# Stage 4 routed experts: the buffers for the split down-projection weights, and the order of the steps on the three engines that feed and use them

A Trainium2 kernel in raw Bass, reviewed for correctness before it was run.

## The reference

~~~python
import numpy as np
import jax
import jax.numpy as jnp
def _softmax(x, axis=-1):
    return jax.nn.softmax(x, axis=axis)
def _gelu(x):
    return jax.nn.gelu(x, approximate=True)
def _silu(x):
    return jax.nn.silu(x)
def _sigmoid(x):
    return jax.nn.sigmoid(x)
def _layernorm(x, axis=-1, eps=1e-05):
    m = jnp.mean(x, axis=axis, keepdims=True)
    v = jnp.var(x, axis=axis, keepdims=True)
    return (x - m) / jnp.sqrt(v + eps)
def _scatter_add(tgt, idx, src, axis=0):
    return tgt.at[idx].add(src)
def _segment_sum(src, seg, n):
    return jax.ops.segment_sum(src, seg, n)
kernel_name = 'mk_seq_preln_d1_jaxref_r4_345135'
def setup_inputs(seed: int=0):
    np.random.seed(seed)
    _w = jnp.asarray
    def _L0_attn_setup():
        import jax, jax.numpy as jnp
        import numpy as np
        EPS = 1e-12
        def _ln(x, g, b):
            m = x.mean(-1, keepdims=True)
            v = x.var(-1, keepdims=True)
            return (x - m) / jnp.sqrt(v + EPS) * g + b
        def _shift(x):
            return jnp.pad(x[:, :-1], ((0, 0), (1, 0), (0, 0)))
        key = jax.random.key(seed)
        ks = jax.random.split(key, 20)
        B, T, H = (4, 512, 512)
        I = 4 * H
        f32 = jnp.float32
        def gamma(k):
            return 1.0 + 0.1 * jax.random.normal(k, (H,), f32)
        def beta(k):
            return 0.1 * jax.random.normal(k, (H,), f32)
        def w(k, i, o):
            return 0.02 * jax.random.normal(k, (i, o), f32)
        return {'x': jax.random.normal(ks[0], (B, T, H), f32), 'ln1_g': gamma(ks[1]), 'ln1_b': beta(ks[2]), 'ln2_g': gamma(ks[3]), 'ln2_b': beta(ks[4]), 'tm_g': gamma(ks[5]), 'tm_b': beta(ks[6]), 'time_decay': -(0.2 + jax.random.uniform(ks[7], (H,), f32)), 'time_first': jax.random.uniform(ks[8], (H,), f32), 'Wk': w(ks[9], H, H), 'Wv': w(ks[10], H, H), 'Wr': w(ks[11], H, H), 'Wo': w(ks[12], H, H), 'bo': jnp.zeros((H,), f32), 'cm_g': gamma(ks[13]), 'cm_b': beta(ks[14]), 'Wck': w(ks[15], H, I), 'Wcv': w(ks[16], I, H), 'Wcr': w(ks[17], H, H)}
    _L0_attn_in = _L0_attn_setup()
    def _L0_ffn_setup():
        import jax, jax.numpy as jnp
        import numpy as np
        B, S, H = (2, 512, 512)
        E, I = (32, 256)
        SI = 1024
        K = 4
        G = 4
        TKG = 2
        SCALE = 2.5
        def _relu2(v):
            r = jax.nn.relu(v)
            return r * r
        key = jax.random.key(seed)
        ks = jax.random.split(key, 7)
        w = 0.02
        return {'x': jax.random.normal(ks[0], (B, S, H), jnp.float32), 'gate_w': jax.random.normal(ks[1], (H, E), jnp.float32) * w, 'e_bias': jax.random.normal(ks[2], (E,), jnp.float32) * 0.01, 'Wu': jax.random.normal(ks[3], (E, H, I), jnp.float32) * w, 'Wd': jax.random.normal(ks[4], (E, I, H), jnp.float32) * w, 'Wsu': jax.random.normal(ks[5], (H, SI), jnp.float32) * w, 'Wsd': jax.random.normal(ks[6], (SI, H), jnp.float32) * w}
    _L0_ffn_in = _L0_ffn_setup()
    _d = {'L0_attn_x': _L0_attn_in['x'], 'L0_attn_ln1_g': _L0_attn_in['ln1_g'], 'L0_attn_ln1_b': _L0_attn_in['ln1_b'], 'L0_attn_ln2_g': _L0_attn_in['ln2_g'], 'L0_attn_ln2_b': _L0_attn_in['ln2_b'], 'L0_attn_tm_g': _L0_attn_in['tm_g'], 'L0_attn_tm_b': _L0_attn_in['tm_b'], 'L0_attn_time_decay': _L0_attn_in['time_decay'], 'L0_attn_time_first': _L0_attn_in['time_first'], 'L0_attn_Wk': _L0_attn_in['Wk'], 'L0_attn_Wv': _L0_attn_in['Wv'], 'L0_attn_Wr': _L0_attn_in['Wr'], 'L0_attn_Wo': _L0_attn_in['Wo'], 'L0_attn_bo': _L0_attn_in['bo'], 'L0_attn_cm_g': _L0_attn_in['cm_g'], 'L0_attn_cm_b': _L0_attn_in['cm_b'], 'L0_attn_Wck': _L0_attn_in['Wck'], 'L0_attn_Wcv': _L0_attn_in['Wcv'], 'L0_attn_Wcr': _L0_attn_in['Wcr'], 'L0_ffn_gate_w': _L0_ffn_in['gate_w'], 'L0_ffn_e_bias': _L0_ffn_in['e_bias'], 'L0_ffn_Wu': _L0_ffn_in['Wu'], 'L0_ffn_Wd': _L0_ffn_in['Wd'], 'L0_ffn_Wsu': _L0_ffn_in['Wsu'], 'L0_ffn_Wsd': _L0_ffn_in['Wsd']}
    _x0 = _d['L0_attn_x']
    _d['L0_attn_x'] = jax.random.normal(jax.random.fold_in(jax.random.key(seed), 1), (1, 2048, 512), dtype=_x0.dtype)
    del _x0
    return _d
def reference(L0_attn_x, L0_attn_ln1_g, L0_attn_ln1_b, L0_attn_ln2_g, L0_attn_ln2_b, L0_attn_tm_g, L0_attn_tm_b, L0_attn_time_decay, L0_attn_time_first, L0_attn_Wk, L0_attn_Wv, L0_attn_Wr, L0_attn_Wo, L0_attn_bo, L0_attn_cm_g, L0_attn_cm_b, L0_attn_Wck, L0_attn_Wcv, L0_attn_Wcr, L0_ffn_gate_w, L0_ffn_e_bias, L0_ffn_Wu, L0_ffn_Wd, L0_ffn_Wsu, L0_ffn_Wsd):
    def _L0_attn_ref(x, ln1_g, ln1_b, ln2_g, ln2_b, tm_g, tm_b, time_decay, time_first, Wk, Wv, Wr, Wo, bo, cm_g, cm_b, Wck, Wcv, Wcr):
        import jax, jax.numpy as jnp
        import numpy as np
        EPS = 1e-12
        def _ln(x, g, b):
            m = x.mean(-1, keepdims=True)
            v = x.var(-1, keepdims=True)
            return (x - m) / jnp.sqrt(v + EPS) * g + b
        def _shift(x):
            return jnp.pad(x[:, :-1], ((0, 0), (1, 0), (0, 0)))
        B, T, H = x.shape
        x1 = _ln(x, ln1_g, ln1_b)
        xln = _ln(x1, tm_g, tm_b)
        xs = _shift(xln)
        mix = xln * time_first + xs * (1.0 - time_first)
        v = xln @ Wv
        r = jax.nn.sigmoid(mix @ Wr)
        dec = jnp.exp(time_decay[None, :] * (T - 1 - jnp.arange(T))[:, None])
        vmix = jnp.einsum('bth,th->bh', v, dec)[:, None, :]
        time_out = r * (vmix @ Wo + bo)
        x2 = x + time_out
        xc = _ln(_ln(x2, ln2_g, ln2_b), cm_g, cm_b)
        xcs = _shift(xc)
        kc = jnp.square(jax.nn.relu(xcs @ Wck))
        vc = kc @ Wcv
        rc = jax.nn.sigmoid(xc @ Wcr)
        return x2 + rc * vc
    def _L0_ffn_ref(x, gate_w, e_bias, Wu, Wd, Wsu, Wsd):
        import jax, jax.numpy as jnp
        import numpy as np
        B, S, H = (2, 512, 512)
        E, I = (32, 256)
        SI = 1024
        K = 4
        G = 4
        TKG = 2
        SCALE = 2.5
        def _relu2(v):
            r = jax.nn.relu(v)
            return r * r
        orig_shape = x.shape
        h = x.reshape(-1, H)
        T = h.shape[0]
        logits = h @ gate_w
        scores = jax.nn.sigmoid(logits)
        sfc = scores + e_bias[None, :]
        per_group = sfc.reshape(T, G, E // G)
        group_scores = jnp.sum(jax.lax.top_k(per_group, 2)[0], axis=-1)
        _, gidx = jax.lax.top_k(group_scores, TKG)
        group_mask = jnp.sum(jax.nn.one_hot(gidx, G, dtype=sfc.dtype), axis=1)
        score_mask = jnp.repeat(group_mask, E // G, axis=-1)
        sfc_masked = jnp.where(score_mask > 0, sfc, 0.0)
        _, topk_idx = jax.lax.top_k(sfc_masked, K)
        topk_w = jnp.take_along_axis(scores, topk_idx, axis=1)
        topk_w = topk_w / (jnp.sum(topk_w, axis=-1, keepdims=True) + 1e-20)
        topk_w = topk_w * SCALE
        combine = jnp.zeros((T, E), scores.dtype).at[jnp.arange(T)[:, None], topk_idx].add(topk_w)
        up = jnp.einsum('th,ehi->tei', h, Wu)
        act = _relu2(up)
        routed = jnp.einsum('tei,te,eih->th', act, combine, Wd)
        shared = _relu2(h @ Wsu) @ Wsd
        out = (routed + shared).reshape(orig_shape)
        return out
    x = L0_attn_x
    x = x + _L0_attn_ref(_layernorm(x, axis=-1), L0_attn_ln1_g, L0_attn_ln1_b, L0_attn_ln2_g, L0_attn_ln2_b, L0_attn_tm_g, L0_attn_tm_b, L0_attn_time_decay, L0_attn_time_first, L0_attn_Wk, L0_attn_Wv, L0_attn_Wr, L0_attn_Wo, L0_attn_bo, L0_attn_cm_g, L0_attn_cm_b, L0_attn_Wck, L0_attn_Wcv, L0_attn_Wcr)
    x = x + _L0_ffn_ref(_layernorm(x, axis=-1), L0_ffn_gate_w, L0_ffn_e_bias, L0_ffn_Wu, L0_ffn_Wd, L0_ffn_Wsu, L0_ffn_Wsd)
    return x
_drawn_inputs = setup_inputs
def setup_inputs(seed=0):
    import zlib
    import numpy as np
    out = dict(_drawn_inputs(seed))
    spreads = {'L0_attn_bo': (0.0, 0.296)}
    factors = {'L0_attn_ln1_g': 6.438,
     'L0_attn_ln1_b': 4.013,
     'L0_attn_ln2_g': 6.96,
     'L0_attn_ln2_b': 7.138,
     'L0_attn_tm_g': 6.871,
     'L0_attn_tm_b': 3.463,
     'L0_attn_time_decay': 2.994,
     'L0_attn_time_first': 7.429,
     'L0_attn_Wr': 4.038,
     'L0_attn_cm_g': 6.785,
     'L0_attn_cm_b': 7.145,
     'L0_attn_Wcr': 4.062,
     'L0_ffn_e_bias': 25.789,
     'L0_ffn_gate_w': 4.668,
     'L0_ffn_Wu': 4.704,
     'L0_ffn_Wd': 4.264,
     'L0_ffn_Wsu': 2.911}
    for name, (base, spread) in spreads.items():
        noise = np.random.default_rng([zlib.crc32(name.encode()), seed]).standard_normal(out[name].shape)
        drawn = base * np.exp(spread * noise) if base else spread * noise
        out[name] = jnp.asarray(drawn.astype(out[name].dtype))
    for name, factor in factors.items():
        out[name] = (out[name] * factor).astype(out[name].dtype)
    return out
~~~

## The kernel before

This version passed the check below.

Parts that the change does not touch are left out, as marked.

~~~python
import concourse.bass as bass
from concourse import mybir
from contextlib import ExitStack
F = mybir.dt.float32
R = mybir.dt.float32r
HALF = mybir.dt.float16
I32 = mybir.dt.int32
U32 = mybir.dt.uint32
ALU = mybir.AluOpType
ACT = mybir.ActivationFunctionType
AX = mybir.AxisListType.X
P = 128
T, H = 2048, 512
NT = T // P
BT = 4
NB = NT // BT
BLK = BT * P
C = H // P
CI = 2048
NCI = CI // P
SI = 1024
NSI = SI // P
E, EI, TOPK, GROUPS = 32, 256, 4, 4
ROUTE_SCALE = 2.5
EPS_OUT, EPS_IN = 1e-5, 1e-12
SLOT_TILES = T * TOPK // P + E
GROUP = 12
GROUP_MUL, GROUP_SHIFT = (1 << 17) // GROUP + 1, 17
PACK = 6
OWNER_BITS = 5
assert E == 1 << OWNER_BITS and SLOT_TILES % GROUP == 0 and GROUP % 4 == 0
assert all(n * GROUP_MUL >> GROUP_SHIFT == n // GROUP and n * GROUP_MUL < 1 << 24 for n in range(SLOT_TILES))
KB = 1024
# ... lines 34 to 46 left out
def program(nc, a, out, scratch):
    ctx = ExitStack()
    sem_names = {}
    def sem(name):
        if name not in sem_names:
            sem_names[name] = ctx.enter_context(nc.semaphore(name))
        return sem_names[name]
    def at(name, shape, dt, kb):
        return nc.alloc_sbuf_tensor_at(name, shape, dt, offset=SBUF0 + int(kb * KB))
    with ctx:
# ... lines 57 to 101 left out
        vmb = at("vmb", [P, C, P], F, 160.5)
        zo = [at(f"zo{n}", [P, H], F, kb) for n, kb in enumerate((162.5, 194.5))]
        chain_f = at("chain_f", [P, 3, 12], F, 184)
        chain_i = at("chain_i", [P, 2, 12], I32, 184.25)
        tm_g, tm_b, decay, tf_g, om_g, tf_b, dsum, dwb, vm = (at(name, [P, C], F, 184.5 + n / 32) for n, name in enumerate(
            ("tm_g", "tm_b", "decay", "tf_g", "om_g", "tf_b", "dsum", "dwb", "vm")))
        r2 = at("r2", [P, NT], F, 184.8125)
        nm2 = at("nm2", [P, NT], F, 184.875)
        bns0, bns1 = (at(name, [P, 4, 6], F, 185 + n / 4) for n, name in enumerate(("bns0", "bns1")))
        bna0, bna1 = (at(name, [P, 4, 2], F, 185.125 + n / 4) for n, name in enumerate(("bna0", "bna1")))
        vring = at("vring", [P, 4, 2 * H], R, 80)
        g2b = at("g2b", [P, 4, H], F, 96)
        f1 = at("f1", [P, 2, BT, H], F, 104)
        f2 = at("f2", [P, BT, H], F, 120)
        hb = at("hb", [P, BT, H], F, 128)
        xcT = [at(f"xcT_{s}", [P, C, BLK + 1], R, 136 + 8.0625 * n) for n, s in enumerate(("hi", "lo"))]
        rc = at("rc", [P, BT, H], F, 152.5)
        ra = at("ra", [P, 2, BLK], F, 160.5)
        ksp = [at(f"ksp_{s}", [P, 2, BLK], R, 164.5 + 4 * n) for n, s in enumerate(("hi", "lo"))]
        hT = [at(f"hT_{c}", [P, 2, BLK], R, kb) for c, kb in enumerate((172.5, 176.5, 196, 186))]
        gw = [at(f"gw_{s}", [P, C, E], R, 180.5 + 0.5 * n) for n, s in enumerate(("hi", "lo"))]
        gwf = at("gwf", [P, C, E], F, 181.5)
        sgT = at("sgT", [E, BLK], F, 182)
        tmp = at("tmp", [P, BT, H], F, 186)
        scores = at("scores", [P, NT, E], F, 194)
        wsu = [at(f"wsu_{s}", [P, C, SI], R, 16 * n) for n, s in enumerate(("hi", "lo"))]
        hT3 = at("hT3", [P, 2, C, BLK], R, 96)
        wsd = [at(f"wsd_{s}", [P, NSI, H], R, 32 + 16 * n) for n, s in enumerate(("hi", "lo"))]
        hTb = at("hTb", [P, 2, 2, C, BLK], R, 64)
        so = at("so", [P, BT, H], F, 172.5)
        raw3 = [at("raw3a", [P, 2, C * 2 * P], F, 120), at("raw3b", [P, 2, C * 2 * P], F, 96)]
        big = [at(f"big{n}", [P, NT, E], F, kb) for n, kb in enumerate((186, 188, 190, 192, 196, 198))]
        cmp4 = at("cmp4", [P, E, E], HALF, 197)
        hot_p = at("hot_p", [P, 2, NT, P], HALF, 186)
        hot_q = at("hot_q", [P, 2, NT, SLOT_TILES], HALF, 152.5)
        iota_p = at("iota_p", [P, P], F, 180.5)
        iota_q = at("iota_q", [P, SLOT_TILES], F, 181)
        token = at("token", [P, NT], F, 181.375)
        four = at("four", [P, NT], F, 181.4375)
        before = at("before", [P, GROUPS, GROUPS], F, 181.5)
        top8 = at("top8", [P, NT, 8], F, 181.5625)
        ebias = at("ebias", [P, E], F, 200)
        small = at("small", [P, 8, NT * GROUPS], F, 182.1875)
        smi = at("smi", [P, 2, NT * GROUPS], I32, 184.1875)
        slot_i = at("slot_i", [P, TOPK, NT], I32, 184.6875)
        share = at("share", [P, NT, E], F, 158.5)
        ends_i = at("ends_i", [P, E], I32, 185.1875)
        owner_i = at("owner_i", [P, SLOT_TILES], I32, 185.3125)
        passes_i = at("passes_i", [P, 2], I32, 185.6875)
        rows_i = at("rows_i", [P, SLOT_TILES + GROUP], I32, 206.5)
        spare = at("spare", [P, SLOT_TILES], F, 207)
        hot_f = at("hot_f", [P, NT, SLOT_TILES], HALF, 194)
        WSLOTS = 8
        w8 = at("w8", [P, WSLOTS, C * EI + EI // P * H], F, 96)
        wu8, wd8 = w8[:, :, 0:C * EI], w8[:, :, C * EI:]
        XRING, YRING = 12, 4
        xg = [at(f"xg{n}", [P, H + E], F, 2.125 * (n % 6) + (186 if n < 6 else 80)) for n in range(XRING)]
        xT4 = at("xT4", [P, 2, C * P], F, 180.5)
        a4 = at("a4", [P, 2, EI], F, 92.75)
        aT4 = at("aT4", [P, 2, 2, EI], R, 164.5)
        yo = at("yo", [P, YRING, H], F, 172.5)
        wds = at("wds", [P, 2, 2, EI // P * H], R, 64)
        idc = at("idc", [P, GROUP], I32, 199.5)
        idy = at("idy", [P, GROUP], I32, 199.625)
        PARTS = 6
        last = [at(f"last{n}", [P, PARTS, 2 * H], F, kb) for n, kb in enumerate((112, 136))]
        rest = [at(f"rest{n}", [P, BT, H], F, kb) for n, kb in enumerate((64, 72))]
        bank = [ctx.enter_context(nc.psum_tensor(f"bank{i}", [P, 512], F)) for i in range(8)]
        block = ctx.enter_context(nc.Block())
        RSQRT_STEPS = 2 + 9
        def rsqrt_of(dve, st, v, y, half, magic, t):
            st.do(nc.vector.tensor_scalar(half, v.bitcast(I32), 1, None, ALU.logical_shift_right))
            st.sync()
            st.do(nc.vector.tensor_scalar(magic, half, -1.0, float(0x5F3759DF), ALU.mult, ALU.add))
            guess = magic.bitcast(F)
            for _ in range(3):
                st.sync()
                st.do(nc.vector.scalar_tensor_tensor(out=t, in0=guess, scalar=-0.5, in1=guess, op0=ALU.mult, op1=ALU.mult))
                st.sync()
                st.do(nc.vector.tensor_tensor(t, t, v, ALU.mult))
                st.sync()
                st.do(nc.vector.scalar_tensor_tensor(out=y, in0=t, scalar=1.5, in1=guess, op0=ALU.add, op1=ALU.mult))
                guess = y
            st.sync()
        def rsqrt(dve, st, v, y):
            rsqrt_of(dve, st, v, y, nsci[:, 0], nsci[:, 1], nsc[:, 15])
        STATS_STEPS = 2 * BT + 1
        def stats(dve, st, src, eps):
            for j in range(BT):
                st.do(nc.vector.bn_stats(bns[:, j], src[:, j]))
            st.sync(apart=True)
            for j in range(BT):
                st.do(nc.vector.bn_aggr(bna[:, j], bns[:, j]))
            st.sync()
            st.do(nc.vector.tensor_scalar(nsc[:, 1], bna[:, :, 1], eps, None, ALU.add))
            st.sync()
        SETS = ((0, 1), (2, 3, 4, 5), (6, 7, 8, 9), (10, 11, 12, 13), (14, 15))
        f1_flat = f1[:].rearrange("p a j d -> p (a j) d")
        def xt(t):
            return f1_flat[:, t] if t < 8 else xq[:, t - 8]
        TURNED = ((4, 5, 6, 7), (4, 5, 6, 7), (4, 5, 2, 3), (4, 5, 2, 3))
        def flat(m):
            return m[:].rearrange("p c n -> p (c n)")
        SPLITS = {"wr": wr, "wcr": wcr, **{f"wck{q}": [wck[0][q], wck[1][q]] for q in range(4)},
                  **{f"wcv{q}": wcv[q // 2] for q in range(4)}}
        SPLIT_ORDER = ("wr", "wcv0", "wcr", "wcv1", "wck0", "wcv2", "wck1", "wck2", "wck3", "wcv3")
        def split_count(name):
            return SPLIT_ORDER.index(name) + 1
        def raw_loaded(name):
            return ("wcv_raw", 16 * int(name[3]) + 16) if name.startswith("wcv") else (f"{name}_raw", 16)
        def act_hi(act, name):
            hi, lo = SPLITS[name]
            loaded, count = raw_loaded(name)
            act.wait_ge(sem(loaded), count)
            nc.scalar.activation(flat(hi), flat(raws[name]), ACT.Copy).then_inc(sem("whi"), 1)
        def dve_lo(dve, name):
            hi, lo = SPLITS[name]
            dve.wait_ge(sem("whi"), split_count(name))
            nc.vector.tensor_tensor(flat(lo), flat(raws[name]), flat(hi), ALU.subtract).then_inc(sem("wlo"), 1)
        def dve_params(dve, st):
            dve.wait_ge(sem("pt_in"), 16 * 4)
            st.do(nc.vector.tensor_tensor(tf_g[:], tf[:], tm_g[:], ALU.mult))
            st.do(nc.vector.tensor_tensor(tf_b[:], tf[:], tm_b[:], ALU.mult))
            st.sync()
            st.do(nc.vector.tensor_tensor(om_g[:], tm_g[:], tf_g[:], ALU.subtract))
            st.do(nc.vector.tensor_copy(xs[:, :, 0:1], tf_b[:].unsqueeze(2)))
            st.sync()
# ... lines 229 to 291 left out
        def pool_mix_lo(pool, b):
            hi, lo = mix[b % 2]
            for c in range(C):
                pool.wait_ge(sem("mixhi_in"), b * C + c + 1)
                nc.gpsimd.tensor_tensor(lo[:, c], mx[b % 2][:, c], hi[:, c], ALU.subtract).then_inc(sem("mixlo_in"), 1)
        def stage1_vector(dve):
            st = Steps(dve, sem("s1_dve"))
# ... lines 299 to 342 left out
        def act_mix_hi(act, b, c):
            hi, lo = mix[b % 2]
            act.wait_ge(sem("mix_in"), b * C + c + 1)
            nc.scalar.activation(hi[:, c], mx[b % 2][:, c], ACT.Copy).then_inc(sem("mixhi_in"), 1)
        def act_turned(act, b):
            for c in range(C):
# ... lines 349 to 361 left out
        def stage1_scalar(act):
# ... lines 363 to 418 left out
            act.wait_ge(sem("gwf_in"), 16)
            nc.scalar.activation(gw[0][:], gwf[:], ACT.Copy).then_inc(sem("gwhi"), 1)
            act_hi_xc(act, 0, first=True)
            act_gate(act, 3, 3)
# ... lines 423 to 457 left out
        def pe_gate(pe, b, *tiles):
            hilo = mix[b % 2]
            for j in tiles:
# ... lines 461 to 466 left out
                split_product(bank[6 + t % 2][:], lambda s, c: hilo[s][:, c, j * P:(j + 1) * P],
                              lambda s, c: wr[s][:, c], C).then_inc(sem("z_in"), 1)
        def pe_beta(pe):
            pe.wait_ge(sem("wv_in"), 16)
# ... lines 471 to 595 left out
        TH_AT = 3
        FRONT, TAIL = 4 * BT + 2 * (STATS_STEPS + RSQRT_STEPS) + 3 * BT, STATS_STEPS + RSQRT_STEPS
        def xx(b, j):
            return f1[:, bass.ds(b & 1, 1), j].rearrange("p a d -> p (a d)")
        def dve_front_x(dve, b, x0=tmp):
            st = Steps(dve, sem("front_dve"), b * FRONT - (0 if isinstance(b, int) and b == 0 else BT))
            wait_apart(dve, sem("x2_in"), 32 if isinstance(b, int) else 16 * b + 16)
            if not isinstance(b, int):
                wait_apart(dve, sem("ht_st"), 16 * C * (b - 1) + 16)
# ... lines 605 to 645 left out
        def dve_lo_xc(dve, b, first=False):
            for c in range(C):
                dve.wait_ge(sem("hiT_in"), b * C + c + 1)
                nc.vector.tensor_tensor(xcT[1][:, c, 1:BLK + 1], bank[TURNED[-1][c] if first else 6 + c % 2][:], xcT[0][:, c, 1:BLK + 1],
                                        ALU.subtract).then_inc(sem("loT_in"), 1)
        def dve_tail_a(dve, b):
            dve.wait_ge(sem("vc_done"), 2 + NCI * (b + 1))
# ... lines 653 to 655 left out
        def dve_tail_b(dve, b):
# ... lines 657 to 663 left out
            for j in range(BT):
                nc.vector.tensor_scalar(hb[:, j], xx(b, j), bna[:, j, 0:1], nsc[:, 2, j:j + 1],
                                        ALU.subtract, ALU.mult).then_inc(sem("h_in"), 1)
            dve.wait_ge(sem("h_in"), b * BT + BT)
            assert st.k == TAIL, (st.k, TAIL)
        def dve_lo_h(dve, b):
            for c in range(C):
                dve.wait_ge(sem("hiTH_in"), b * C + c + 1)
                nc.vector.tensor_tensor(hT[c][:, 1], bank[6 + c % 2][:], hT[c][:, 0],
                                        ALU.subtract).then_inc(sem("loTH_in"), 1)
        def stage2_vector(dve, front):
            dve.wait_ge(sem("par2_in"), 16 * 4)
# ... lines 676 to 683 left out
            dve.wait_ge(sem("gwhi"), 1)
            nc.vector.tensor_tensor(gw[1][:], gwf[:], gw[0][:], ALU.subtract).then_inc(sem("gwlo"), 1)
            for j in range(BT):
                nc.vector.tensor_tensor(xx(0, j), xx(0, j), f2[:, j], ALU.add).then_inc(sem("sum0_in"), 1)
# ... lines 688 to 707 left out
        def act_hi_xc(act, b, first=False):
# ... lines 709 to 711 left out
            else:
                for s in range(2):
                    nc.scalar.activation(xcT[s][:, :, 0:1], xcT[s][:, :, BLK:BLK + 1], ACT.Copy).then_inc(sem("carry2"), 1)
                act.wait_ge(sem("carry2"), 2 + 2 * b)
            for c in range(C):
                act.wait_ge(sem("trT_in"), b * C + c + 1)
                nc.scalar.activation(xcT[0][:, c, 1:BLK + 1], bank[TURNED[-1][c] if first else 6 + c % 2][:], ACT.Copy).then_inc(sem("hiT_in"), 1)
        def act_rc(act, b):
            act.wait_ge(sem("u_in"), b * BT + 4)
# ... lines 721 to 734 left out
        def act_inner_hi(act, n, i):
            act.wait_ge(sem("sq"), n + 1)
            act.wait_ge(sem("vc_done"), n + 1)
            nc.scalar.activation(ksp[0][:, i % 2], ra[:, i % 2], ACT.Copy).then_inc(sem("khi_in"), 1)
        def act_hi_h(act, b, c):
            act.wait_ge(sem("trH_in"), b * C + c + 1)
            act.wait_ge(sem("ht_st"), 16 * C * b + 16)
            nc.scalar.activation(hT[c][:, 0], bank[6 + c % 2][:], ACT.Copy).then_inc(sem("hiTH_in"), 1)
        def act_router_before(act, b, i):
            if i == TH_AT:
# ... lines 745 to 749 left out
        def act_router_behind(act, b, i):
# ... lines 751 to 753 left out
            if i == TH_AT + 2:
                wait_apart(act, sem("tsc_in"), b + 1)
                nc.scalar.activation(scores[:, bass.ds(b * BT, BT)].rearrange("p j e -> p (j e)"), bank[6][:, 0:BT * E],
                                     ACT.Copy).then_inc(sem("sc_in"), 1)
        EARLY = {0: "wcv2", 1: "wck1", 2: "wck2", 3: "wck3", 5: "wcv3"}
        def act_block2(act, b, first=False, last=False):
# ... lines 760 to 776 left out
        def pool_inner(pool, n, i):
            pool.wait_ge(sem("khi_in"), n + 1)
            nc.gpsimd.tensor_tensor(ksp[1][:, i % 2], ra[:, i % 2], ksp[0][:, i % 2],
                                    ALU.subtract).then_inc(sem("klo_in"), 1)
        def stage2_gpsimd(pool):
            with pool.Fori(0, NB) as b:
# ... lines 783 to 805 left out
        def pe_turn_norm(pe, b, c):
# ... lines 807 to 810 left out
            m.then_inc(sem("trH_in"), 1)
        def pe_inner(pe, b, i, n, up, down, router, rc_done=None):
            if router and i == TH_AT + 2:
                pe.wait_ge(sem("sg_in"), b + 1)
# ... lines 815 to 851 left out
        def pe_block2(pe, b, first=False, last=False):
            pe.wait_ge(sem("loT_in"), b * C + C)
            for j in range(BT):
# ... lines 855 to 858 left out
                split_product(bank[6 + j % 2][:], lambda s, c: xcT[s][:, c, 1 + j * P:1 + (j + 1) * P],
                              lambda s, c: wcr[s][:, c], C).then_inc(sem("rcp_in"), 1)
            def down(i):
                if i == 0:
                    pe.wait_ge(sem("u_in"), b * BT + 4)
# ... lines 864 to 936 left out
        def pe_block3(pe, b, router=False, between={}):
            pe.wait_ge(sem("hb_in"), 16 * b + 16)
            def down(i):
                if i == 0:
                    if b == 0:
# ... lines 942 to 975 left out
        def part3(m, which, k):
            if which == "u":
                return wsu[m][:, :, 2 * k * P:2 * (k + 1) * P], raw3[k % 2][:, 0].rearrange("p (c n) -> p c n", c=C)
            return wsd[m][:, 2 * k:2 * k + 2], raw3[k % 2][:, 1].rearrange("p (c n) -> p c n", c=2)
        def act_hi3(act, *parts):
            for which, k in parts:
                act.wait_ge(sem(f"raw3_in{k % 2}"), 32 * (k // 2) + 32)
                act.wait_ge(sem("kc_in"), N3)
                dst, src = part3(0, which, k)
                nc.scalar.activation(dst, src, ACT.Copy).then_inc(sem("w3hi"), 1)
        def lo3(engine, ops, *parts):
            for which, k in parts:
                engine.wait_ge(sem("w3hi"), ORDER3.index((which, k)) + 1)
                hi, src = part3(0, which, k)
                ops.tensor_tensor(part3(1, which, k)[0], src, hi, ALU.subtract).then_inc(sem(f"ws{which}_lo{k // 2}"), 1)
        LATE3 = {2: 4, 3: 5, 4: 6, 5: 7}
        def act_block3(act, b, router=False, last=False):
# ... lines 993 to 1000 left out
        def act_rows3(act, b, router=False):
# ... lines 1002 to 1005 left out
            for j in (2, 3, 0, 1):
                nc.scalar.activation(so[:, j], bank[j][:], ACT.Copy).then_inc(sem("sh_in"), 1)
        def stage3_scalar(act):
            act_hi3(act, *ORDER3[:4])
# ... lines 1010 to 1245 left out
            run(v.tensor_copy(filled, bank[6][:, 0:SLOT_TILES]))
            run(v.scalar_tensor_tensor(out=row, in0=filled, scalar=0.0, in1=spare[:], op0=ALU.is_equal, op1=ALU.mult))
            run(v.scalar_tensor_tensor(out=row, in0=filled, scalar=-1.0, in1=row, op0=ALU.add, op1=ALU.add))
            st.do(v.memset(rows_i[:, SLOT_TILES:], 0))
            st.sync()
            v.tensor_copy(rows_i[:, 0:SLOT_TILES], row).then_inc(sem("rows_in"), 1)
            for s in range(XRING):
                if s == 6:
                    dve.wait_ge(sem("kc_in"), N3 + 2 * NSI)
                v.memset(xg[s][:], 0.0).then_inc(sem("xg_zero"), 1)
        N4 = N3 + (NB - 1) * NSI
        def passes_of(engine):
            return engine.value_load(passes_i[0:1, 0:1], min_val=E // GROUP - 1, max_val=PASSES - 1)
        PASSES = SLOT_TILES // GROUP
        def owners(engine, g, n=GROUP):
            for k in range(n):
                if k % PACK == 0:
                    word = engine.value_load(owner_i[0:1, bass.ds(g + k, 1)], min_val=0,
                                             max_val=(1 << OWNER_BITS * PACK) - 1)
                yield k, (word >> OWNER_BITS * (k % PACK)) & E - 1
        def owners_apart(engine, g, n):
            for k in range(n):
                j = k % (PACK - 2)
                if j == 0:
                    word = engine.value_load(owner_i[0:1, bass.ds(g + k - 2, 1)], min_val=0,
                                             max_val=(1 << OWNER_BITS * PACK) - 1)
                yield k, (word >> OWNER_BITS * j) & E - 1, (word >> OWNER_BITS * (j + 2)) & E - 1
        def x_count(i, t):
            return 16 * i + 16 * (t // XRING) + 16
        def first_owners(engine, n):
            return [e for _, e in owners(engine, 0, n)]
        def slot_of(ring, e):
            return ring[:, bass.ds(e & WSLOTS - 1, 1)].rearrange("p a n -> p (a n)")
        def up3(pe, i):
            pe_inner_up(pe, N4 + i, i, wsu, lambda s, c: hT3[:, s, c], kc=6)
        def down3(pe, i):
            pe_inner_down(pe, N4 + i, i, NSI - 1, lambda s: wsd[s][:, i], to=2)
        def stage4_tensor(pe, down2):
            def tin(i, t, u):
                s = t % XRING
                pe.wait_ge(sem(f"xg_in{s}"), x_count(i, t))
                pe.wait_ge(sem("xt4"), GROUP * i + t + 1)
                for c in range(C):
                    m = nc.tensor.transpose(bank[6 + u][:, c * P:(c + 1) * P], xg[s][:, c * P:(c + 1) * P], ident[:])
                m.then_inc(sem("t4"), 1)
            def up(g, u, e):
                pe.wait_ge(sem("win"), e + 1)
                pe.wait_ge(sem("xt4"), g + 3)
                pe.wait_ge(sem("r4"), g + 1)
                for c in range(C):
                    m = nc.tensor.matmul(bank[4 + u][:, 0:EI], xT4[:, u, c * P:(c + 1) * P],
                                         slot_of(wu8[:, :, c * EI:(c + 1) * EI], e), start=c == 0, stop=c == C - 1)
                m.then_inc(sem("u4"), 1)
            def turn(g, u):
                pe.wait_ge(sem("s4"), g + 1)
                pe.wait_ge(sem("al4"), g + 1)
                for c in range(EI // P):
                    m = nc.tensor.transpose(bank[2 + u][:, c * P:(c + 1) * P], a4[:, u, c * P:(c + 1) * P], ident[:])
                m.then_inc(sem("at4"), 1)
            def down(g, u):
                pe.wait_ge(sem("al4"), g + 3)
                pe.wait_ge(sem("wl4"), g + 1)
                pe.wait_ge(sem("y4"), g + 1)
                split_product(bank[u][:], lambda s, c: aT4[:, u, s, c * P:(c + 1) * P],
                              lambda s, c: wds[:, u, s, c * H:(c + 1) * H], EI // P).then_inc(sem("d4"), 1)
            def step(i, t, e, more=True):
                g, u = GROUP * i + t, t % 2
                up(g, u, e)
                if more:
                    tin(i, t + 2, u)
                down(g - 2, u)
                turn(g - 1, 1 - u)
            down2(NSI - 2)
            pe.wait_ge(sem("owner_in"), 1)
            passes = passes_of(pe)
            early = first_owners(pe, 2)
            pe.wait_ge(sem("rows_in"), 1)
            tin(0, 0, 0)
            tin(0, 1, 1)
            down2(NSI - 1)
            pe.wait_ge(sem("kc_free"), N4 + 2)
            up(0, 0, early[0])
            tin(0, 2, 0)
            up(1, 1, early[1])
            tin(0, 3, 1)
            pe.wait_ge(sem("sh_in"), (NB - 2) * BT + 1)
            turn(0, 0)
            pe.wait_ge(sem("sh_in"), (NB - 1) * BT)
            with pe.Fori(0, PASSES - 1) as i, pe.If(i < passes):
                for k, e in owners(pe, GROUP * i + 2):
                    step(i, 2 + k, e)
            n = GROUP - 2
            for k, e in owners(pe, GROUP * passes + 2, n):
                step(passes, 2 + k, e, more=k < n - 2)
            final = GROUP * passes + GROUP - 1
            pe.wait_ge(sem("hb_in"), 16 * (NB - 1 + PIECES))
            turn(final, 1)
            up3(pe, 0)
            down(final - 1, 0)
            up3(pe, 1)
            down(final, 1)
            for i in range(2, NSI):
                up3(pe, i)
                down3(pe, i - 2)
            down3(pe, NSI - 2)
            down3(pe, NSI - 1)
        def stage4_scalar(act):
            def x_in(g, u):
                act.wait_ge(sem("t4"), g + 1)
                act.wait_ge(sem("u4"), g + 1)
                nc.scalar.activation(xT4[:, u], bank[6 + u][:], ACT.Copy).then_inc(sem("xt4"), 1)
            def relu(g, u):
                act.wait_ge(sem("u4"), g + 3)
                act.wait_ge(sem("at4"), g + 1)
                nc.scalar.activation(a4[:, u], bank[4 + u][:, 0:EI], ACT.Relu).then_inc(sem("r4"), 1)
            def a_hi(g, u):
                act.wait_ge(sem("at4"), g + 3)
                act.wait_ge(sem("d4"), g + 1)
                nc.scalar.activation(aT4[:, u, 0], bank[2 + u][:, 0:EI], ACT.Copy).then_inc(sem("ah4"), 1)
            def w_hi(g, u, e):
                act.wait_ge(sem("d4"), g + 1)
                wait_apart(act, sem("win"), e + 1)
                nc.scalar.activation(wds[:, u, 0], slot_of(wd8, e), ACT.Copy).then_inc(sem("wh4"), 1)
            def take_y(i, t, u, e, first=False):
                g = GROUP * i + t
                act.wait_ge(sem("d4"), g + 3)
                if not first:
                    act.wait_ge(sem(f"y_st{u}"), (g - u) * 8 - 8 * YRING + 16)
                nc.scalar.activation(yo[:, t % YRING], bank[u][:], ACT.Copy,
                                     scale=xg[t % XRING][:, bass.ds(H + e, 1)]).then_inc(sem("y4"), 1)
            def step(i, t, before, e, more=True, first=False):
                g, u = GROUP * i + t, t % 2
                relu(g, u)
                if more:
                    x_in(g + 2, u)
                a_hi(g - 1, 1 - u)
                take_y(i, t - 2, u, before, first)
                w_hi(g, u, e)
            act.wait_ge(sem("owner_in"), 1)
            passes = passes_of(act)
            early = first_owners(act, YRING + 2)
            act.wait_ge(sem("kc_in"), N4)
            w_hi(0, 0, early[0])
            x_in(0, 0)
            x_in(1, 1)
            w_hi(1, 1, early[1])
            act_rows3(act, NB - 2)
            relu(0, 0)
            x_in(2, 0)
            relu(1, 1)
            x_in(3, 1)
            a_hi(0, 0)
            act.wait_ge(sem("bs_st"), 16 * NB)
            for t in range(2, YRING + 2):
                step(0, t, early[t - 2], early[t], first=True)
            with act.Fori(0, PASSES - 1) as i, act.If(i < passes):
                for k, before, e in owners_apart(act, GROUP * i + YRING + 2, GROUP):
                    step(i, YRING + 2 + k, before, e)
            n = GROUP - YRING - 2
            for k, before, e in owners_apart(act, GROUP * passes + YRING + 2, n + 2):
                t = YRING + 2 + k
                if k < n:
                    step(passes, t, before, e, more=k < n - 2)
                else:
                    if k == n:
                        a_hi(GROUP * passes + GROUP - 1, 1)
                    act_inner_up(act, N4 + k - n, k - n, kc=6)
                    take_y(passes, t - 2, t % 2, before)
                    act_inner_hi(act, N4 + k - n, k - n)
        def stage4_vector(dve):
            def square4(g, u):
                dve.wait_ge(sem("r4"), g + 3)
                nc.vector.tensor_tensor(a4[:, u], a4[:, u], a4[:, u], ALU.mult).then_inc(sem("s4"), 1)
            def a_lo(g, u):
                dve.wait_ge(sem("ah4"), g + 1)
                nc.vector.tensor_tensor(aT4[:, u, 1], bank[2 + u][:, 0:EI], aT4[:, u, 0],
                                        ALU.subtract).then_inc(sem("al4"), 1)
            def w_lo(g, u, e):
                dve.wait_ge(sem("wh4"), g + 1)
                nc.vector.tensor_tensor(wds[:, u, 1], slot_of(wd8, e), wds[:, u, 0], ALU.subtract).then_inc(sem("wl4"), 1)
            def step(g, u, e):
                square4(g, u)
                a_lo(g - 1, 1 - u)
                w_lo(g, u, e)
            dve.wait_ge(sem("owner_in"), 1)
            passes = passes_of(dve)
            early = first_owners(dve, 2)
            w_lo(0, 0, early[0])
            w_lo(1, 1, early[1])
            square4(0, 0)
            square4(1, 1)
            a_lo(0, 0)
            with dve.Fori(0, PASSES - 1) as i, dve.If(i < passes):
                for k, e in owners(dve, GROUP * i + 2):
                    step(GROUP * i + 2 + k, k % 2, e)
            rest = GROUP * passes
            for k, e in owners(dve, rest + 2, GROUP - 2):
                step(rest + 2 + k, k % 2, e)
            a_lo(rest + GROUP - 1, 1)
        HALF_PASS, PIECES = GROUP // 2, 4
        def gather(pool, t, row):
            pool.indirect_dma_start(out=xg[t % XRING][:], out_offset=None, in_=h_d,
                                    in_offset=bass.IndirectOffsetOnAxis(ap=row.bitcast(U32), axis=0),
                                    bounds_check=T - 1, oob_is_err=False).then_inc(sem(f"xg_in{t % XRING}"), 16)
        def first_gathers(pool, first, n):
            if first == 0:
                pool.wait_ge(sem("rows_in"), 1)
                pool.wait_ge(sem("h_st"), 16 * NB + 16)
                pool.wait_ge(sem("share_st"), 16)
            for t in range(first, first + n):
                pool.wait_ge(sem("xg_zero"), t + 1)
                gather(pool, t, rows_i[:, t:t + 1])
        def stage4_gpsimd(pool):
            def add_rows(i, k, row):
                g = GROUP * i + k
                wait_apart(pool, sem("y4"), g + 3)
                u = k % 2
                if not isinstance(g, int) or g > 1:
                    wait_apart(pool, sem(f"y_st{u}"), (g - u) * 8)
                pool.indirect_dma_start(out=(res_d, shx_d)[u], out_offset=bass.IndirectOffsetOnAxis(ap=row.bitcast(U32), axis=0),
                                        in_=yo[:, k % YRING], in_offset=None, bounds_check=T - 1, oob_is_err=False,
                                        compute_op=ALU.add).then_inc(sem(f"y_st{u}"), 16)
            def copy_rows(tile, name, at, n, first):
                nc.gpsimd.tensor_copy(tile[:, at:at + n], rows_i[:, bass.ds(first, n)]).then_inc(sem(name), 1)
            def landed_rows(i, first):
                for s in range(first, first + HALF_PASS):
                    wait_apart(pool, sem(f"xg_in{s}"), x_count(i, s))
            def first_pass():
                for k in range(GROUP):
                    add_rows(0, k, rows_i[:, k:k + 1])
                    gather(pool, k, rows_i[:, GROUP + k:GROUP + k + 1])
# ... lines 1477 to 1480 left out
            def whole_pass(i, last=False):
                for k in range(GROUP):
                    if k in (0, HALF_PASS):
                        if not last:
                            wait_apart(pool, sem("idc_in"), 2 * i + k // HALF_PASS)
                        wait_apart(pool, sem("idy_in"), 2 * i + k // HALF_PASS)
                    if k == 3:
                        copy_rows(idy, "idy_in", HALF_PASS, HALF_PASS, GROUP * i + HALF_PASS)
                        if not last:
                            landed_rows(i, HALF_PASS)
                            copy_rows(idc, "idc_in", HALF_PASS, HALF_PASS, GROUP * i + GROUP + HALF_PASS)
                    if k == 9 and not last:
                        copy_rows(idy, "idy_in", 0, HALF_PASS, GROUP * i + GROUP)
                        landed_rows(i + 1, 0)
                        copy_rows(idc, "idc_in", 0, HALF_PASS, GROUP * i + 2 * GROUP)
                    if last and k == GROUP - 1:
                        pool_inner(pool, N4, 0)
                    add_rows(i, k, idy[:, k:k + 1])
                    if not last:
                        gather(pool, k, idc[:, k:k + 1])
            passes = passes_of(pool)
# ... lines 1502 to 1508 left out
        def stage4_sync(sp):
            sp.wait_ge(sem("owner_in"), 1)
            with sp.Fori(1, E // WSLOTS) as r:
                for s in range(WSLOTS):
                    end = sp.value_load(ends_i[0:1, bass.ds(WSLOTS * r + s - WSLOTS, 1)], min_val=1, max_val=SLOT_TILES)
                    wait_apart(sp, sem("d4"), end + 2)
                    landed(sp, 2 * r + s // 4 - 1, s % 4)
                    load(sp, WSLOTS * r + s, s)
# ... lines 1517 to 1519 left out
            for n in range(PIECES):
                wait_apart(sp, sem("d4"), end + 2 + 2 * n)
                s, c = n // 2, slice(n % 2 * 2, n % 2 * 2 + 2)
                sp.dma_start(hT3[:, s, c].bitcast(F), hT_d[NB - 1][:, s, c]).then_inc(sem("hb_in"), 16)
        part_rows = lambda m: m[0:T - BLK].rearrange("(p n r) d -> p n (r d)", p=P, n=PARTS)
        rest_rows = lambda m: m[T - BLK:T].rearrange("(j p) d -> p j d", p=P)
        def stage5_sync(sp):
            passes = passes_of(sp)
            for u, rows in enumerate((res_d, shx_d)):
                wait_apart(sp, sem(f"y_st{u}"), 8 * GROUP * passes + 8 * GROUP)
                for n in range(PARTS):
                    sp.dma_start(last[u][:, n], part_rows(rows)[:, n]).then_inc(sem(f"part_in{n}"), 16)
                sp.dma_start(rest[u][:], rest_rows(rows)).then_inc(sem(f"part_in{PARTS}"), 16)
            for n in range(PARTS):
                sp.wait_ge(sem("o5"), n + 1)
                sp.dma_start(part_rows(out[0])[:, n], last[0][:, n]).then_inc(sem("o_st"), 16)
            for j in range(BT):
                sp.wait_ge(sem("o5"), PARTS + 1 + j + 1)
                sp.dma_start(rest_rows(out[0])[:, j], rest[0][:, j]).then_inc(sem("o_st"), 16)
            sp.wait_ge(sem("o_st"), 16 * (PARTS + BT))
        def stage5_vector(dve):
# ... lines 1541 to 1543 left out
            dve.wait_ge(sem(f"part_in{PARTS}"), 16 + 32)
            nc.vector.tensor_tensor(rest[0][:], rest[0][:], rest[1][:], ALU.add).then_inc(sem("o5"), 1)
            dve.wait_ge(sem("o5"), PARTS + 1)
            for j in range(BT):
                dve.wait_ge(sem("sum3"), j + 1)
                nc.vector.tensor_tensor(rest[0][:, j], rest[0][:, j], bank[2 + j][:], ALU.add).then_inc(sem("o5"), 1)
        def stage5_scalar(act):
            for i in range(2, NSI):
# ... lines 1552 to 1589 left out
def kernel(**inputs):
# ... lines 1591 to 1596 left out
    for name, value in inputs.items():
        v = _np.ascontiguousarray(value)
        arrays[f"in_{name}"] = v
        args[name] = nc.dram_tensor(f"in_{name}", v.shape, _mybir.dt.from_np(v.dtype), kind="ExternalInput").ap()
    out = nc.dram_tensor("out", (1, T, H), _mybir.dt.float32, kind="ExternalOutput").ap()
    program(nc, args, out, lambda name, shape: nc.dram_tensor(name, shape, F).ap())
# ... lines 1603 to 1605 left out
~~~

## The change

The high half of each routed tile's down weights gets a ring of three buffers instead of two, so ScalarE can round a tile's weights while the two tiles before it are still in flight. The third buffer takes the space of `ksp_lo`, which is idle during most of stage 4; the low halves stay double-buffered. TensorE now turns tile g-1 before the down product of g-2, and ScalarE splits weights before it takes the finished rows, so that less work waits behind `d4`.

~~~diff
--- before.py
+++ after.py
@@ -159,9 +159,10 @@
         xT4 = at("xT4", [P, 2, C * P], F, 180.5)
         a4 = at("a4", [P, 2, EI], F, 92.75)
         aT4 = at("aT4", [P, 2, 2, EI], R, 164.5)
         yo = at("yo", [P, YRING, H], F, 172.5)
-        wds = at("wds", [P, 2, 2, EI // P * H], R, 64)
+        wd_hi = [at(f"wd_hi{n}", [P, EI // P * H], R, kb) for n, kb in enumerate((64, 68, 168.5))]
+        wd_lo = at("wd_lo", [P, 2, EI // P * H], R, 72)
         idc = at("idc", [P, GROUP], I32, 199.5)
         idy = at("idy", [P, GROUP], I32, 199.625)
         PARTS = 6
         last = [at(f"last{n}", [P, PARTS, 2 * H], F, kb) for n, kb in enumerate((112, 136))]
@@ -1275,8 +1276,10 @@
         def first_owners(engine, n):
             return [e for _, e in owners(engine, 0, n)]
         def slot_of(ring, e):
             return ring[:, bass.ds(e & WSLOTS - 1, 1)].rearrange("p a n -> p (a n)")
+        def wd_parts(t):
+            return wd_hi[(t + 1) % 3][:], wd_lo[:, t % 2]
         def up3(pe, i):
             pe_inner_up(pe, N4 + i, i, wsu, lambda s, c: hT3[:, s, c], kc=6)
         def down3(pe, i):
             pe_inner_down(pe, N4 + i, i, NSI - 1, lambda s: wsd[s][:, i], to=2)
@@ -1301,21 +1304,22 @@
                 pe.wait_ge(sem("al4"), g + 1)
                 for c in range(EI // P):
                     m = nc.tensor.transpose(bank[2 + u][:, c * P:(c + 1) * P], a4[:, u, c * P:(c + 1) * P], ident[:])
                 m.then_inc(sem("at4"), 1)
-            def down(g, u):
+            def down(g, u, t):
+                parts = wd_parts(t)
                 pe.wait_ge(sem("al4"), g + 3)
                 pe.wait_ge(sem("wl4"), g + 1)
                 pe.wait_ge(sem("y4"), g + 1)
                 split_product(bank[u][:], lambda s, c: aT4[:, u, s, c * P:(c + 1) * P],
-                              lambda s, c: wds[:, u, s, c * H:(c + 1) * H], EI // P).then_inc(sem("d4"), 1)
+                              lambda s, c: parts[s][:, c * H:(c + 1) * H], EI // P).then_inc(sem("d4"), 1)
             def step(i, t, e, more=True):
                 g, u = GROUP * i + t, t % 2
                 up(g, u, e)
                 if more:
                     tin(i, t + 2, u)
-                down(g - 2, u)
                 turn(g - 1, 1 - u)
+                down(g - 2, u, t - 2)
             down2(NSI - 2)
             pe.wait_ge(sem("owner_in"), 1)
             passes = passes_of(pe)
             early = first_owners(pe, 2)
@@ -1340,11 +1344,11 @@
             final = GROUP * passes + GROUP - 1
             pe.wait_ge(sem("hb_in"), 16 * (NB - 1 + PIECES))
             turn(final, 1)
             up3(pe, 0)
-            down(final - 1, 0)
+            down(final - 1, 0, GROUP - 2)
             up3(pe, 1)
-            down(final, 1)
+            down(final, 1, GROUP - 1)
             for i in range(2, NSI):
                 up3(pe, i)
                 down3(pe, i - 2)
             down3(pe, NSI - 2)
@@ -1361,12 +1365,13 @@
             def a_hi(g, u):
                 act.wait_ge(sem("at4"), g + 3)
                 act.wait_ge(sem("d4"), g + 1)
                 nc.scalar.activation(aT4[:, u, 0], bank[2 + u][:, 0:EI], ACT.Copy).then_inc(sem("ah4"), 1)
-            def w_hi(g, u, e):
-                act.wait_ge(sem("d4"), g + 1)
+            def w_hi(g, t, e):
+                if not (isinstance(g, int) and g < 3):
+                    act.wait_ge(sem("d4"), g)
                 wait_apart(act, sem("win"), e + 1)
-                nc.scalar.activation(wds[:, u, 0], slot_of(wd8, e), ACT.Copy).then_inc(sem("wh4"), 1)
+                nc.scalar.activation(wd_parts(t)[0], slot_of(wd8, e), ACT.Copy).then_inc(sem("wh4"), 1)
             def take_y(i, t, u, e, first=False):
                 g = GROUP * i + t
                 act.wait_ge(sem("d4"), g + 3)
                 if not first:
@@ -1378,24 +1383,24 @@
                 relu(g, u)
                 if more:
                     x_in(g + 2, u)
                 a_hi(g - 1, 1 - u)
+                w_hi(g, t, e)
                 take_y(i, t - 2, u, before, first)
-                w_hi(g, u, e)
             act.wait_ge(sem("owner_in"), 1)
             passes = passes_of(act)
             early = first_owners(act, YRING + 2)
             act.wait_ge(sem("kc_in"), N4)
             w_hi(0, 0, early[0])
             x_in(0, 0)
             x_in(1, 1)
-            w_hi(1, 1, early[1])
             act_rows3(act, NB - 2)
             relu(0, 0)
             x_in(2, 0)
             relu(1, 1)
             x_in(3, 1)
             a_hi(0, 0)
+            w_hi(1, 1, early[1])
             act.wait_ge(sem("bs_st"), 16 * NB)
             for t in range(2, YRING + 2):
                 step(0, t, early[t - 2], early[t], first=True)
             with act.Fori(0, PASSES - 1) as i, act.If(i < passes):
@@ -1419,29 +1424,31 @@
             def a_lo(g, u):
                 dve.wait_ge(sem("ah4"), g + 1)
                 nc.vector.tensor_tensor(aT4[:, u, 1], bank[2 + u][:, 0:EI], aT4[:, u, 0],
                                         ALU.subtract).then_inc(sem("al4"), 1)
-            def w_lo(g, u, e):
+            def w_lo(g, t, e):
+                hi, lo = wd_parts(t)
+                dve.wait_ge(sem("d4"), g + 1)
                 dve.wait_ge(sem("wh4"), g + 1)
-                nc.vector.tensor_tensor(wds[:, u, 1], slot_of(wd8, e), wds[:, u, 0], ALU.subtract).then_inc(sem("wl4"), 1)
-            def step(g, u, e):
-                square4(g, u)
-                a_lo(g - 1, 1 - u)
-                w_lo(g, u, e)
+                nc.vector.tensor_tensor(lo, slot_of(wd8, e), hi, ALU.subtract).then_inc(sem("wl4"), 1)
+            def step(g, t, e):
+                square4(g, t % 2)
+                a_lo(g - 1, 1 - t % 2)
+                w_lo(g, t, e)
             dve.wait_ge(sem("owner_in"), 1)
             passes = passes_of(dve)
             early = first_owners(dve, 2)
             w_lo(0, 0, early[0])
-            w_lo(1, 1, early[1])
             square4(0, 0)
             square4(1, 1)
             a_lo(0, 0)
+            w_lo(1, 1, early[1])
             with dve.Fori(0, PASSES - 1) as i, dve.If(i < passes):
                 for k, e in owners(dve, GROUP * i + 2):
-                    step(GROUP * i + 2 + k, k % 2, e)
+                    step(GROUP * i + 2 + k, 2 + k, e)
             rest = GROUP * passes
             for k, e in owners(dve, rest + 2, GROUP - 2):
-                step(rest + 2 + k, k % 2, e)
+                step(rest + 2 + k, 2 + k, e)
             a_lo(rest + GROUP - 1, 1)
         HALF_PASS, PIECES = GROUP // 2, 4
         def gather(pool, t, row):
             pool.indirect_dma_start(out=xg[t % XRING][:], out_offset=None, in_=h_d,
~~~

## The check

The check is the build for the chip, then a run in the instruction-level simulator with its race detector on. The run must end, and the outputs must be finite and agree with the reference within bounds. The ways it can end:

A. it passes
B. a data race: two accesses to the same memory (SBUF, PSUM or DRAM) that nothing orders, a PSUM bank conflict among them
C. a semaphore race: a wait that different increments can meet, or an increment or clear that is not ordered with a wait and can change what the wait sees
D. deadlock or hang: instructions wait on each other for ever, whether the build finds the cycle, the simulator stops, or the run times out
E. NaN or inf turns up in an output or on the way
F. wrong values: finite, but they differ from the reference by more than the check allows
G. a read of memory that was never written or still holds another tile's data, or an access out of bounds
H. the build refuses the kernel: no space, an operand or instruction that the hardware rules do not allow, or a check of the builder such as low-precision accumulation
I. the chip stops the program with an error

## The review, before the run

**Map (KiB).** `wd_hi0` is 64–68, `wd_hi1` 68–72, `wd_hi2` 168.5–172.5 and `wd_lo` 72–80. `aT4` ends at 168.5 and `yo` starts at 172.5, so nothing spills. In the printed lines the overlaid tensors are `hTb[:, 0]` (64–80), `ksp_lo` (168.5–172.5), `rest0` (64–72) and `rest1` (72–80).

**Ring indices.** `wd_hi[(t + 1) % 3]` and `t % 2` stay consistent across passes, because 12 is divisible by 3 and by 2. The last tiles map as t=9 → `wd_hi1`, t=10 → `wd_hi2`, t=11 → `wd_hi0`.

**Reuse inside the loop.** Old waits such as `d4 >= 1` and `d4 >= 2` before any down product imply a start value of 2, so `down(g)` leaves `d4` at g+3.
- `w_hi(g)` overwrites tile g-3's buffer and waits `d4 >= g`, which is `down(g-3)`. Correct. The exemption for g<3 covers first uses only.
- `w_lo(g)` overwrites g-2 and waits `d4 >= g + 1`. Correct.
- DVE's read of the high half precedes `down` through `wl4`.

**Start.**
- `w_hi(0)` and `w_hi(2)` lie in `hTb[:, 0]`, behind ScalarE's `kc_in >= N4`.
- `w_hi(1)` lies in `ksp_lo`. It now follows `a_hi(0, 0)`, which waits for `turn(0, 0)`. On TensorE that comes after `down2(NSI - 1)`, the last reader of `ksp_lo`. Safe.

**Deadlock.** `turn(g-1)` needs `square4(g-1)` and `a_lo(g-3)`. `down(g-2)` needs `a_lo(g-2)`, `w_lo(g-2)` and `take_y(g-4)`. `w_lo(g)` needs `down(g-2)`, which depends on no later DVE step. `relu(g)` already implies that `win` has been reached, so moving `w_hi` ahead of `take_y` adds no cycle. PSUM banks keep their guards.

**Tail, `ksp_lo`.** `pool_inner(pool, N4, 0)` writes 168.5–170.5 after `khi_in`. That follows `take_y` of t=10, hence `d4` of t=10, the last user of `wd_hi2`. Safe. The second half follows `take_y` of t=11.

**Tail, `rest`: least trust.** Let N = `GROUP * passes + GROUP`. `stage5_sync` loads `rest[0]` into 64–72 once `y_st0` reaches `8 * GROUP * passes + 8 * GROUP` = 8N. That is N/2 even tiles at 16 each, so the last of them is t=10. The chain behind it is:
- scatter of t=10 ← `y4` ← `take_y(10)` ← `d4` of `down(final - 1, 0, GROUP - 2)`.

TensorE then still runs `up3(pe, 1)` and `down(final, 1, GROUP - 1)`. That last product, t=11, reads `wd_hi0` at 64–68. DVE's `w_lo` of t=11 also reads `wd_hi0`, and nothing in the chain has seen it either: `down(final - 1)` needs only `a_lo(10)` and `w_lo(10)`.

SP's last visible `d4` waits are `end + 2 + 2 * n`. They must be met before `turn(final, 1)`, when `d4` is at most N, so they cannot cover `down(final)`, which makes it N+2. The six `last[0]` transfers issued first are not waited for.

The old layout matched these gates. Odd tiles used `wds[:, 1]` at 72–80, under `rest[1]`, which waits for `y_st1` and so for `down(final)`. Even tiles sat under `rest[0]`. The new three-way ring breaks that parity while `stage5_sync` stays unchanged. The DMA write to 64–68 is unordered with the reads by TensorE and DVE. In time the DMA probably comes later, so values may well be right, but no semaphore orders them.

`wd_hi1` (last used by t=9) under `rest[0]`, and `wd_lo` under `rest[1]`, are correctly gated.

**Shapes and numerics.** Views are still [P, 1024], sliced by `H`; dtypes and split arithmetic are unchanged. Every buffer is written before it is read.

Chances: A 14%, B 76%, C 2%, D 3%, E 1%, F 2%, G 1%, H 1%, I 0%.

Forecast: B.

## The result

The version failed with a data race.

~~~text
RaceCondition: Single-core race (core 0)
WRITE(rest0_207) without proper synchronization with prior op READ(wd_hi0_199) which is PE instruction #4280, but this WRITE is only synchronized with PE instructions through #4265. The current op is SDMA packets on HWDGE queue of SP (qSPDynamicHW) engines 0,1,2,3,4,5,6,7,8,9,10,11,12,13,14,15 (#244 on engine 0).
Prior Instruction I-10631 :  PE Matmult out=[dt.float32@bank1_set:[[512, 128], [1, 512]]] in=[dt.float32r@wd_hi0_199_set:[[1024, 128], [1, 512]], dt.float32r@aT4_197_set+768:[[1024, 128], [1, 128]]] start_tensor_calc=False stop_tensor_calc=False tile_size=(128, 128) tile_position=(0, 0) 
Current Instruction I-1007 :  SP DMACopy out=[dt.float32@rest0_207_set:[[2048, 128], [512, 4], [1, 512]]] in=[dt.float32@res_d_set+786432:[[512, 128], [65536, 4], [1, 512]]] queue=qSPDynamicHW mode=Copy oob_is_err=True cce_op=AluOpType.bypass single_packet=False ant_dge_precooked=True  update:S[part_in6]+=16
~~~

## The repair

A later version passed the same check. Against the failing version:

~~~diff
--- before.py
+++ after.py
@@ -154,20 +154,20 @@
         WSLOTS = 8
         w8 = at("w8", [P, WSLOTS, C * EI + EI // P * H], F, 96)
         wu8, wd8 = w8[:, :, 0:C * EI], w8[:, :, C * EI:]
         XRING, YRING = 12, 4
         xg = [at(f"xg{n}", [P, H + E], F, 2.125 * (n % 6) + (186 if n < 6 else 80)) for n in range(XRING)]
         xT4 = at("xT4", [P, 2, C * P], F, 180.5)
         a4 = at("a4", [P, 2, EI], F, 92.75)
         aT4 = at("aT4", [P, 2, 2, EI], R, 164.5)
         yo = at("yo", [P, YRING, H], F, 172.5)
-        wd_hi = [at(f"wd_hi{n}", [P, EI // P * H], R, kb) for n, kb in enumerate((64, 68, 168.5))]
-        wd_lo = at("wd_lo", [P, 2, EI // P * H], R, 72)
+        wd_hi = [at(f"wd_hi{n}", [P, EI // P * H], R, kb) for n, kb in enumerate((72, 64, 168.5))]
+        wd_lo = [at(f"wd_lo{n}", [P, EI // P * H], R, kb) for n, kb in enumerate((68, 76))]
         idc = at("idc", [P, GROUP], I32, 199.5)
         idy = at("idy", [P, GROUP], I32, 199.625)
         PARTS = 6
         last = [at(f"last{n}", [P, PARTS, 2 * H], F, kb) for n, kb in enumerate((112, 136))]
         rest = [at(f"rest{n}", [P, BT, H], F, kb) for n, kb in enumerate((64, 72))]
         bank = [ctx.enter_context(nc.psum_tensor(f"bank{i}", [P, 512], F)) for i in range(8)]
         block = ctx.enter_context(nc.Block())
         RSQRT_STEPS = 2 + 9
         def rsqrt_of(dve, st, v, y, half, magic, t):
@@ -1272,19 +1272,19 @@
                                              max_val=(1 << OWNER_BITS * PACK) - 1)
                 yield k, (word >> OWNER_BITS * j) & E - 1, (word >> OWNER_BITS * (j + 2)) & E - 1
         def x_count(i, t):
             return 16 * i + 16 * (t // XRING) + 16
         def first_owners(engine, n):
             return [e for _, e in owners(engine, 0, n)]
         def slot_of(ring, e):
             return ring[:, bass.ds(e & WSLOTS - 1, 1)].rearrange("p a n -> p (a n)")
         def wd_parts(t):
-            return wd_hi[(t + 1) % 3][:], wd_lo[:, t % 2]
+            return wd_hi[(t + 1) % 3][:], wd_lo[t % 2][:]
         def up3(pe, i):
             pe_inner_up(pe, N4 + i, i, wsu, lambda s, c: hT3[:, s, c], kc=6)
         def down3(pe, i):
             pe_inner_down(pe, N4 + i, i, NSI - 1, lambda s: wsd[s][:, i], to=2)
         def stage4_tensor(pe, down2):
             def tin(i, t, u):
                 s = t % XRING
                 pe.wait_ge(sem(f"xg_in{s}"), x_count(i, t))
                 pe.wait_ge(sem("xt4"), GROUP * i + t + 1)
~~~

## Which parts matter

Each of these was run through the same check:

- only the part of the repair at lines 1281 to 1281 (from `return wd_hi[(t + 1) % 3][:], wd_lo[:, t % 2]`) of the failing version: was refused by the build ("AssertionError: tensor_tensor partition size mismatch: AP[0] has 2 partitions, AP[1] has 128 partitions /   line 1584, in program: @block.vector /   line 1589, in _: stage4_vector(dve)")

## Why

**The fault.** Two placements and one gate do not agree. `wd_hi` puts its first buffer at 64 KiB. `rest` puts `rest0` at 64 to 72 KiB, so `rest0` covers `wd_hi0` (64–68) and `wd_hi1` (68–72).

In `stage5_sync` the only wait before the load of `rest[0]` is `wait_apart(sp, sem(f"y_st{u}"), 8 * GROUP * passes + 8 * GROUP)` with u = 0. Let N = `GROUP * passes + GROUP`. Each even tile adds 16 to `y_st0`, so 8N means all N/2 even tiles have been scattered, the last being t=10 of the final pass. Behind that scatter stands `y4` from `take_y` of t=10, and behind it the `d4` increment of `down(final - 1, 0, GROUP - 2)`. That is the last point on TensorE that SP knows of.

In TensorE's code `up3(pe, 1)` and `down(final, 1, GROUP - 1)` come later. For t=11, `wd_hi[(t + 1) % 3]` is `wd_hi[0]`, so this last product reads 64–68.

**The message.** The read goes to `bank1` with `aT4` at +768. `aT4` is `[P, 2, 2, EI]`, and 768 = 512 + 256 is u = 1, s = 1, so the tile is odd. Only t=5 and t=11 of a pass are odd and use `wd_hi0`. All of these except the final t=11 precede `down(final - 1, ...)`, so the final t=11 remains. The printed gap, #4280 against #4265, fits a read after the last covered product. The lines of `pe_inner_up` are left out, so the 15 instructions cannot be counted exactly.

Before the change, `wds` was indexed by u. Odd tiles lay at 72–80, under `rest1`, and even tiles at 64–72, under `rest0`. Each load's gate matched the parity of the data beneath it. A ring of three does not follow parity.

**The repair.** `wd_hi0` moves to 72, under `rest1`. The load of `rest1` waits for `y_st1` at 8N, which includes the scatter of t=11 and therefore `down(final, ...)`. `wd_hi1` moves to 64; its last tile is t=9, which TensorE finishes before t=10.

Taking 72 displaces the low halves. `wd_lo0` goes to 68, under `rest0`, last used by t=10; `wd_lo1` stays at 76. They are no longer adjacent, so `wd_lo` becomes a list and `wd_parts` indexes it with `wd_lo[t % 2][:]`.

This is a cure: the bytes now sit under gates that already cover their last readers, and no wait was loosened. The `wd_parts` line only follows from the list. Run alone, it was refused by the build, because on the old tensor it indexes the partition dimension and leaves 2 partitions. The placement lines were not run alone.

Another way would be to wait for `y_st1` before loading `rest[0]`; not run.

**Not settled.** The tool names one read. DVE's `w_lo` of t=11 also reads `wd_hi0`, and no visible line orders it before the load. Whether the checker would have reported it is not shown.

## On a chip

On a chip nothing would hold SP's DMA back until TensorE had read the last tile's high weights; the Trainium skill's page "Trainium Architecture — The Big Picture" says that engines synchronize only through semaphores and that unsynced concurrent access to the same memory is a real hazard. If the load landed first, any routed rows of the last tile would be computed with residual rows in place of the high halves of its weights. By the code the load waits for a scatter and is issued after six other transfers, which it does not wait for, so TensorE may finish first, but no timing is shown.

## The review in hindsight

The forecast was right, and so was the place. The deciding step was to overlay `rest` on the new ring, count `y_st0` at 8N as the even tiles through t=10, and then find `down(final, 1, GROUP - 1)` behind that point with `wd_hi[(11 + 1) % 3]` at 64–68. The tool's `rest0`, `wd_hi0` and `bank1` match this.

The review also closed another possible cover, SP's `d4` waits on the `hT3` pieces. They must be met while `d4` is at most N, whereas the last product brings it to N+2. Without that step the conclusion would have stayed open.

It added that DVE's read for t=11 is unordered as well. The visible lines support that, but the tool reported only TensorE's read. There is no real flaw in the argument.

## What to carry to other kernels

When a ring changes its depth, list every tensor placed over the same bytes, later stages included, and work out which slot the last tiles land in. A gate that counts only even or only odd tiles can match one slot of a two-deep ring by parity; a three-deep ring puts both parities in every slot. For each later writer, find the last instruction on each engine that its waits prove complete, then look for readers behind that point on every engine that reads the bytes.
